# A change to a kernel

A Trainium2 kernel in raw Bass. Each change is traced through the code before it is run; then its result is given, and at the end why.

## The inputs

From the reference program:

~~~python
kernel_name = 'mk_gnn_preln_d2_gnn_r64_f4a013'
~~~

The reference program's inputs, by name, type and shape:

~~~text
x: float32 [100000, 48]
src: int32 [50000]
dst: int32 [50000]
edge_attr_40: float32 [50000, 40]
edge_weight: float32 [50000]
node_type_119: int32 [100000]
node_vec: float32 [100000]
L0_gnn_W1: float32 [48, 40]
L0_gnn_b1: float32 [48]
L0_gnn_W2: float32 [48, 48]
L0_gnn_b2: float32 [48]
L0_gnn_emb: float32 [119, 32]
L0_gnn_adaptW: float32 [32, 32]
L0_gnn_gamma: float32 [48]
L0_gnn_beta: float32 [48]
~~~

## The kernel

This version passes the check below. Parts that the changes do not touch are left out, as marked.

~~~python
from contextlib import ExitStack
import concourse.bass as bass
from concourse import mybir
F32 = mybir.dt.float32
I32 = mybir.dt.int32
BF16 = mybir.dt.bfloat16
ALU = mybir.AluOpType
ACT = mybir.ActivationFunctionType
AX = mybir.AxisListType.X
P = 128
N = 100000
H = 48
R = 40
NZ = 119
G = 32
J = 784
NP = P * J
NPACK = 3
JZ = 261
JN = JZ * NPACK
U = 7
C = 392
NB = C // U
E = C * P
GROUPS = (range(0, 4), range(4, 7))
MW = H + 2
JT = 28
NT = J // JT
CUTOFF = 6.0
EPS = 1e-5
PI = 3.141592653589793
ROUND = 12582912.0
assert NP >= N and P * JN >= N and NB % 2 == 0 and JT * NT == J and NT % 2 == 0
CSRC, CDST, ESRC, SPARE, BASE, CUT = range(6)
NF = 6
def in_pairs(eng, n, step, last_two=False):
    for r in range(3):
        step(0, r)
    pairs = (n - 1) // 2 - last_two
    with eng.Fori(1, pairs) as i:
        step(i, 1)
        step(i, 2)
    step(pairs, 1)
    if last_two:
        step(pairs, 2)
        step(pairs, 3)
SETUP = 38
CHAIN_X = 8
CHAIN_Y = 5
CHAIN_D = {"a": 6, "b": 4, "c": 5, 1: 2, 2: 2}
PAIRS = NT // 2
STORES = (3, 2, 1)
def landed(eng, i, r, s_sca):
    chunks = U * (r - 1)
    for q in range(2):
        eng.wait_ge(s_sca[q], (i * U + (chunks + 1 - q) // 2) * 16)
def half(i, r):
    return i + r // 2
def build(nc, xm, src_col, dst_col, w_col, src_row, dst_row, attrT, types, w1T, b1, w2T, b2, embT,
          adaptT, gamma, beta, out):
    ctx = ExitStack()
    with ctx:
        def sb(name, shape, dt=F32):
            return ctx.enter_context(nc.sbuf_tensor(name, shape, dt))
        def ps(name, shape, dt=F32):
            return ctx.enter_context(nc.psum_tensor(name, shape, dt))
        def sem(name):
            return ctx.enter_context(nc.semaphore(name))
        def dram(name, rows, width):
            return nc.dram_tensor(name, [rows, width], F32, kind="Internal").ap()
        sums = [[dram(f"sums{l}_{q}", NP + P, MW if l == 0 else H) for q in range(2)] for l in range(3)]
        gtab = [dram(f"gtab{l}", NP, H) for l in range(2)]
        x1tab = dram("x1tab", NP, H)
# ... lines 74 to 165 left out
        ones = sb("ones", [P, 2 * JT])
        assert 6 * C <= 2 * JT * H and 2 * U * P <= 2 * JT * H
        p_z = ps("p_z", [P, 2, 512])
        p_h = ps("p_h", [H, 512])
# ... lines 170 to 183 left out
        s_set = sem("s_set")
        s_nop = {e: sem(f"s_nop_{e}") for e in ("pool", "act", "dve", "pe", "sp")}
        s_row = [sem(f"s_row{q}") for q in range(2)]
        s_att = [sem(f"s_att{q}") for q in range(2)]
# ... lines 188 to 214 left out
        L = []
# ... lines 216 to 240 left out
        def hold(eng, name, s, v):
            eng.wait_ge(s, v)
            eng.nop().then_inc(s_nop[name], 1)
        def rows_of(table, n, t):
            w = n * table.shape[1]
            return table[0:NP, :].rearrange("(p j) f -> p (j f)", p=P)[:, bass.ds(t * w, w)]
        ZR = 56
        def zero_table(eng, table, done):
            view = table[0:NP, :].rearrange("(p j) f -> p (j f)", p=P)
            w = ZR * table.shape[1]
            for c in range(J // ZR):
                eng.dma_start(view[:, c * w:(c + 1) * w], zero[:, 0:w]).then_inc(done, 16)
            eng.dma_start(table[NP:NP + P, :], zero[:, 0:table.shape[1]]).then_inc(done, 16)
        ZD = 16 * (J // ZR + 1)
        ZS = J // (NB // 2)
        def zero_slice(eng, l, i):
            w = ZS * H
            eng.dma_start(sums[l][1][0:NP, :].rearrange("(p j) f -> p (j f)", p=P)[:, bass.ds(i * w, w)],
                          zero[:, 0:w]).then_inc(s_zeroed[l], 16)
        def pair_of(buf, w):
            return buf[:].rearrange("p q j f -> p (q j f)")[:, 0:2 * JT * w]
        @block.sync
        def _(sp):
            def dense_0():
                def load(i):
                    sp.dma_start(pair_of(dx, H + 1), rows_of(xm, 2 * JT, i)).then_inc(d_x[0][0], 16)
                    sp.dma_start(pair_of(da, MW), rows_of(sums[0][0], 2 * JT, i)).then_inc(d_a[0][0], 16)
                def store(i):
                    hold(sp, "sp", d_made[0], i + 1)
                    o = pair_of(do, H)
                    sp.dma_start(rows_of(gtab[0], 2 * JT, i), o).then_inc(d_out[0][0], 16)
                    sp.dma_start(rows_of(sums[1][0], 2 * JT, i), o).then_inc(d_out[0][0], 16)
                def store_x1(i):
                    hold(sp, "sp", d_y, i * 2 + 2)
                    sp.dma_start(rows_of(x1tab, 2 * JT, i), pair_of(dy, H)).then_inc(d_yout, 16)
                def turn(i):
                    hold(sp, "sp", d_used, i + 1)
                    hold(sp, "sp", d_deg, i * 2 + 2)
                    hold(sp, "sp", d_xb, i * 2 + 2)
                    hold(sp, "sp", d_st, i * 2 + 2)
                    load(i + 1)
                    if not isinstance(i, int):
                        store(i - 1)
                    store_x1(i)
# ... lines 285 to 293 left out
            def dense_12(l):
                def load(i, r):
                    q = r % 2
                    if l == 2:
                        sp.dma_start(pair_of((dh, dc)[q], H), rows_of(x1tab, 2 * JT, i * 2 + r)).then_inc(d_x[l][q], 16)
                    sp.dma_start(pair_of((da, dx)[q], H), rows_of(sums[l][0], 2 * JT, i * 2 + r)).then_inc(d_a[l][q], 16)
                def store(i, r):
                    q = r % 2
                    hold(sp, "sp", d_made[l], i * 2 + r + 1)
                    o = pair_of((do, dy)[q], H)
                    for table in ((gtab[1], sums[2][0]) if l == 1 else (out,)):
                        sp.dma_start(rows_of(table, 2 * JT, i * 2 + r), o).then_inc(d_out[l][q], 16)
                def turn(i, r):
                    store(i, r)
                    load(i, r + 2)
# ... lines 309 to 327 left out
            def load_batch(i, r):
                q = r % 2
                b = i * 2 + r
                cols = bass.ds(b * (U * P), U * P)
                sp.dma_start(srow[:, q, :], src_row[0:1, cols].to_broadcast([P, U * P])).then_inc(s_row[q], 16)
                sp.dma_start(drow[:, q, :], dst_row[0:1, cols].to_broadcast([P, U * P])).then_inc(s_row[q], 16)
            def load_att(i, r):
                q = r % 2
                sp.dma_start(att[:, q, :], attrT[:, bass.ds((i * 2 + r) * (U * P), U * P)]).then_inc(s_att[q], 16)
# ... lines 337 to 339 left out
            def prefetch(i, r):
                b = i * 2 + r
                hold(sp, "sp", s_same, b * U)
                load_batch(i, r + 1)
                hold(sp, "sp", s_hid, b * 2)
                load_att(i, r + 1)
            with sp.Fori(0, (NB - 2) // 2) as i:
                prefetch(i, 1)
                prefetch(i, 2)
                zero_slice(sp, 1, i)
            zero_slice(sp, 1, (NB - 2) // 2)
            for l in range(3):
                if l > 0:
                    t = L[l - 1]
                    def load_rows(i, r, t=t):
                        q = r % 2
                        cols = bass.ds((i * 2 + r) * (U * P), U * P)
                        sp.dma_start(srow[:, q, :], src_row[0:1, cols].to_broadcast([P, U * P])).then_inc(t["row"][q], 16)
                    if l == 1:
                        sp.wait_ge(s_same, NB * U)
                    else:
                        sp.wait_ge(L[0]["same"], NB)
                    load_rows(0, 0)
                    load_rows(0, 1)
                    with sp.Fori(0, (NB - 2) // 2) as i:
                        for r in (1, 2):
                            hold(sp, "sp", t["same"], i * 2 + r)
                            load_rows(i, r + 1)
                        if l == 1:
                            zero_slice(sp, 2, i)
                    if l == 1:
                        zero_slice(sp, 2, (NB - 2) // 2)
                sca = s_sca if l == 0 else L[l - 1]["sca"]
                for q in range(2):
                    sp.wait_ge(sca[q], 16 * C // 2)
                if l == 0:
                    dense_0()
                else:
                    dense_12(l)
        @block.gpsimd
        def _(pool):
            pool.iota(iota_f[:], [[1, JZ]], base=0, channel_multiplier=0,
                      allow_small_or_imprecise_dtypes=True).then_inc(s_iota, 1)
            pool.iota(iota_b[:], [[1, NZ]], base=0, channel_multiplier=0,
                      allow_small_or_imprecise_dtypes=True).then_inc(s_iota, 1)
            pool.iota(part[:], [[0, 1]], base=0, channel_multiplier=1,
                      allow_small_or_imprecise_dtypes=True).then_inc(s_iota, 1)
            pool.iota(ncentre[:], [[0, 1]], base=-(JN - 1) // 2, channel_multiplier=-JN,
                      allow_small_or_imprecise_dtypes=True).then_inc(s_iota, 1)
            pool.memset(upto[:], 1.0).then_inc(s_iota, 1)
            pool.memset(ident[:], 0.0).then_inc(s_iota, 1)
            pool.wait_ge(s_iota, 6)
            pool.affine_select(out=upto[:], in_=upto[:], compare_op=ALU.is_ge, fill=0.0, base=0,
                               pattern=[[-1, P]], channel_multiplier=1).then_inc(s_iota, 1)
            pool.affine_select(out=ident[:], in_=ident[:], compare_op=ALU.not_equal, fill=1.0, base=0,
                               pattern=[[-1, P]], channel_multiplier=1).then_inc(s_iota, 1)
            def edge_pass(table, width, dst_tables, s_gi, s_g, rows, s_si, s_sm, s_sc, rows_free, zeroed):
                def gather(q, k):
                    pool.indirect_dma_start(rows[:, q, k, :], None, table,
                                            bass.IndirectOffsetOnAxis(gidx[:, q, k:k + 1], 0)).then_inc(s_g[q], 16)
                def scatter(i, r, k):
                    c = U * r + k
                    q = c % 2
                    before_it = i * U + c // 2
                    if isinstance(before_it, int):
                        if before_it > 0:
                            pool.wait_ge(s_sc[q], 16 * before_it)
                    else:
                        hold(pool, "pool", s_sc[q], before_it * 16)
                    pool.indirect_dma_start(dst_tables[q], bass.IndirectOffsetOnAxis(scidx[:, r % 2, k:k + 1], 0),
                                            sm[:, r % 2, k, 0:width], None, compute_op=ALU.add).then_inc(s_sc[q], 16)
                def ready(i, r):
                    b = i * 2 + r
                    hold(pool, "pool", s_gi, b + 1)
                    s_free, per = rows_free
                    if isinstance(b, int):
                        if b >= 2:
                            hold(pool, "pool", s_free, (b - 1) * per)
                    else:
                        hold(pool, "pool", s_free, (b - 1) * per)
                def sums_ready(i, r):
                    b = i * 2 + r
                    hold(pool, "pool", s_sm, b + 1)
                    hold(pool, "pool", s_si, b + 1)
                def step(i, r):
                    ready(i, r)
                    for k in range(U):
                        gather(r % 2, k)
                        if k == 0:
                            sums_ready(i, r - 2)
                        scatter(i, r - 2, k)
                for r in range(2):
                    ready(0, r)
                    for k in range(U):
                        gather(r, k)
                for s, v in zeroed:
                    pool.wait_ge(s, v)
                step(0, 2)
                step(0, 3)
                with pool.Fori(1, (NB - 2) // 2) as i:
                    step(i, 2)
                    step(i, 3)
                for r in range(2):
                    sums_ready((NB - 2) // 2, r)
                    for k in range(U):
                        scatter((NB - 2) // 2, r, k)
            def accumulate(l):
                def step(i, r):
                    q = r % 2
                    hold(pool, "pool", d_a[l][q], (half(i, r) + 1) * 16)
                    for m in range(2):
                        pool.dma_start(pair_of((da, dx)[q], H)[:, m * JT * H:(m + 1) * JT * H],
                                       rows_of(sums[l][1], JT, i * 4 + (2 * r + m)),
                                       accum_op=ALU.add).then_inc(d_acc[l][q], 16)
                in_pairs(pool, PAIRS, step)
            def dense_0():
                def add_sums(i):
                    hold(pool, "pool", d_a[0][0], i * 16 + 16)
                    for m in range(2):
                        pool.dma_start(pair_of(da, MW)[:, m * JT * MW:(m + 1) * JT * MW],
                                       rows_of(sums[0][1], JT, i * 2 + m), accum_op=ALU.add).then_inc(d_acc[0][0], 16)
                def row_like(v):
                    return v.unsqueeze(1).to_broadcast([P, JT, H])
                def step(i, last=False):
                    for q in range(2):
                        pool.wait_ge(d_x[0][0], i * 16 + 16)
                        if not isinstance(i, int) or i > 0:
                            pool.wait_ge(d_y, i * 2)
                        pool.tensor_tensor(xb[:, q, :, :], dx[:, q, :, 0:H], row_like(bet[:]), ALU.add).then_inc(d_xb, 1)
                    for q in range(2):
                        pool.wait_ge(d_tot, i + 1)
                        if not isinstance(i, int) or i > 0:
                            pool.wait_ge(d_n, i * 2)
                        pool.tensor_tensor(st[:, q, :, :], da[:, q, :, 0:H],
                                           itot[:, q, :].unsqueeze(2).to_broadcast([P, JT, H]), ALU.mult).then_inc(d_st, 1)
                    for q in range(2):
                        pool.wait_ge(d_h, i * 2 + q + 1)
                        pool.wait_ge(d_st, i * 2 + q + 1)
                        pool.tensor_tensor(st[:, q, :, :], dh[:, q, :, :], st[:, q, :, :], ALU.add).then_inc(d_h2, 1)
                    if not last:
                        add_sums(i + 1)
                    for q in range(2):
                        pool.wait_ge(d_n, i * 2 + q + 1)
                        pool.tensor_tensor(dh[:, q, :, :], dh[:, q, :, :], row_like(gam[:]), ALU.mult).then_inc(d_gm, 1)
                    for q in range(2):
                        pool.wait_ge(d_gm, i * 2 + q + 1)
                        if not isinstance(i, int) or i > 0:
                            pool.wait_ge(d_yout, i * 16)
                            pool.wait_ge(d_made[0], i)
                        pool.tensor_tensor(dy[:, q, :, :], dh[:, q, :, :], xb[:, q, :, :], ALU.add).then_inc(d_y, 1)
                add_sums(0)
                step(0)
                with pool.Fori(1, PAIRS - 1) as i:
                    step(i)
                step(PAIRS - 1, last=True)
            edge_pass(xm, MW, sums[0], s_gidx, s_gat, xg, s_sidx, s_smc, s_sca, (s_msg, 1), [(s_zeroed[0], 2 * ZD)])
            for q in range(2):
                pool.wait_ge(s_sca[q], 16 * C // 2)
            dense_0()
            for l in (1, 2):
                t = L[l - 1]
                if l == 1:
                    pool.wait_ge(d_out[0][0], 32 * PAIRS)
                else:
                    for q in range(2):
                        pool.wait_ge(d_out[1][q], 16 * STORES[1] * PAIRS // 2)
                edge_pass(gtab[l - 1], H, sums[l], t["gidx"], t["gat"], gx, t["sidx"], t["smc"], t["sca"],
                          (t["sum"], 1), [(s_zeroed[l], 16 * (NB // 2) + 32)])
                for q in range(2):
                    pool.wait_ge(t["sca"][q], 16 * C // 2)
                accumulate(l)
        @block.scalar
        def _(act):
            act.dma_start(w1T_s[:], w1T).then_inc(s_const, 16)
            act.dma_start(b1_s[:], b1).then_inc(s_const, 16)
            act.dma_start(w2_s[0:H, :], w2T).then_inc(s_const, 16)
            act.dma_start(w2_s[H:H + 1, :], b2).then_inc(s_const, 16)
            act.dma_start(embT_s[:], embT).then_inc(s_const, 16)
            act.dma_start(adT_s[:], adaptT).then_inc(s_const, 16)
            act.dma_start(gam[:], gamma.to_broadcast([P, H])).then_inc(s_const, 16)
            act.dma_start(bet[:], beta.to_broadcast([P, H])).then_inc(s_const, 16)
            act.wait_ge(s_iota, 8)
            act.activation(identf[:], ident[:], ACT.Copy).then_inc(s_uc, 1)
            act.wait_ge(s_u, 1)
            act.activation(u_s[:], p_v[0:G, 0, 0:NZ], ACT.Copy).then_inc(s_uc, 1)
            act.wait_ge(s_u, 2)
            act.activation(tt_s[:], p_v[0:NZ, 1, 0:NZ], ACT.Copy).then_inc(s_uc, 1)
            act.wait_ge(s_arg, 1)
            act.activation(t1[:, 1, :], t1[:, 0, :], ACT.Sin, scale=PI / (2 * CUTOFF)).then_inc(s_sin, 1)
            def distances(i, r):
                q = r % 2
                b = i * 2 + r
                act.wait_ge(s_row[q], (half(i, r) + 1) * 32)
                if not isinstance(b, int) or b > 0:
                    act.wait_ge(s_mask, b * 2)
                for w, rows in enumerate((srow, drow)):
                    act.activation(dist[:, w, :], rows[:, q, :], ACT.Abs, bias=ncentre[:, 0:1]).then_inc(s_dist, 1)
            def hidden(i, r, m):
                b = i * 2 + r
                act.wait_ge(s_hid, b * 2 + m + 1)
                if m == 0 and (not isinstance(b, int) or b > 0):
                    act.wait_ge(s_gate, b)
                act.activation(hT[0:H, m * (U * P // 2):(m + 1) * (U * P // 2)], p_h[:, 0:U * P // 2],
                               ACT.Silu, bias=b1_s[:, 0:1]).then_inc(s_silu, 1)
            def messages(i, r):
                q = r % 2
                b = i * 2 + r
                first = isinstance(b, int) and b == 0
                act.wait_ge(s_tr, b + 1)
                if not first:
                    act.wait_ge(s_tv, b * 2)
                act.activation(ohT[:], p_t[:], ACT.Copy).then_inc(s_trc, 1)
                if not (isinstance(b, int) and b >= NB - 2):
                    distances(i, r + 2)
                act.wait_ge(s_nm, b + 1)
                for k in range(U):
                    last = act.activation(sq[:, k, :], xg[:, q, k, 0:H], ACT.Square, bias=nm[:, k:k + 1],
                                          accum_out=ss[:, k:k + 1])
                last.then_inc(s_ss, 1)
                act.wait_ge(s_ss, b * 2 + 1)
                act.activation(sd[:], ss[:], ACT.Sqrt, scale=1.0 / H, bias=epsc[:, 0:1]).then_inc(s_ss, 1)
                hidden(i, r, 0)
                act.wait_ge(s_nmr, b + 1)
                if not first:
                    act.wait_ge(s_msg, b)
                for k in range(U):
                    last = act.activation(hn[:, k, :], xg[:, q, k, 0:H], ACT.Relu, bias=nmr[:, k:k + 1],
                                          scale=rs[:, k:k + 1])
                last.then_inc(s_hn, 1)
                hidden(i, r, 1)
                copy_sums(i, r, s_sum, s_smc, s_sca, MW)
            def copy_sums(i, r, s_sum, s_smc, s_sca, w):
                b = i * 2 + r
                act.wait_ge(s_sum, b + 1)
                if not isinstance(b, int) or b >= 2:
                    landed(act, i, r, s_sca)
                act.activation(sm[:, r % 2, :, 0:w], p_s[:, :, 0:w], ACT.Copy).then_inc(s_smc, 1)
            act.wait_ge(s_iota, 8)
            act.wait_ge(s_const, 8 * 16)
            act.wait_ge(s_set, SETUP)
            distances(0, 0)
            distances(0, 1)
            in_pairs(act, NB, messages, last_two=True)
            def norm(m, i):
                for q in range(2):
                    act.wait_ge(d_req[m], i * 4 + q + 1)
                    act.activation(dq[:, q, :, :], dc[:, q, :, :], ACT.Square).then_inc(d_ans[m], 1)
                for q in range(2):
                    act.wait_ge(d_req[m], i * 4 + q + 3)
                    act.activation(rroot[:, q, :], rsq[:, q, :], ACT.Sqrt, scale=1.0 / H, bias=epsc[:, 0:1]).then_inc(d_ans[m], 1)
            def dense_step(i):
                norm("a", i)
                act.wait_ge(d_acc[0][0], i * 32 + 32)
                if not isinstance(i, int) or i > 0:
                    act.wait_ge(d_used, i)
                for q in range(2):
                    act.activation(rdeg[:, q, :], da[:, q, :, H + 1], ACT.Sqrt, bias=1.0).then_inc(d_deg, 1)
                if not isinstance(i, int) or i > 0:
                    norm("c", i - 1)
                norm("b", i)
            dense_step(0)
            with act.Fori(1, PAIRS) as i:
                dense_step(i)
            norm("c", PAIRS - 1)
            for l in (1, 2):
                t = L[l - 1]
                in_pairs(act, NB, lambda i, r: copy_sums(i, r, t["sum"], t["smc"], t["sca"], H))
        @block.tensor
        def _(pe):
            pe.wait_ge(s_const, 8 * 16)
            pe.matmul(p_v[0:G, 0, 0:NZ], adT_s[:], embT_s[:], start=True, stop=True).then_inc(s_u, 1)
            pe.wait_ge(s_uc, 2)
            pe.matmul(p_v[0:NZ, 1, 0:NZ], u_s[:], embT_s[:], start=True, stop=True).then_inc(s_u, 1)
            pe.wait_ge(s_uc, 3)
            pe.wait_ge(s_set, SETUP)
            def lookups(i, r, ks):
                b = i * 2 + r
                first = isinstance(b, int) and b == 0
                if 0 in ks:
                    pe.wait_ge(s_mask, b * 2 + 2)
                for k in ks:
                    for w in range(2):
                        if not (first and k == 0):
                            pe.wait_ge(s_zr, b * (2 * U) + 2 * k + w - 1)
                        for m in range(NPACK):
                            last = pe.matmul(p_z[:, w, 0:JZ], mask[:, r % 2, w, k * P:(k + 1) * P], ztab[:, m, :],
                                             start=(m == 0), stop=(m == NPACK - 1))
                        last.then_inc(s_zp, 1)
            def step(i, r, ahead=True):
                q = r % 2
                b = i * 2 + r
                first = isinstance(b, int) and b == 0
                def look(*ks):
                    if ahead:
                        lookups(i, r + 1, ks)
                hw = U * P // 2
                def hidden(m):
                    if not (first and m == 0):
                        hold(pe, "pe", s_silu, b * 2 + m)
                    pe.matmul(p_h[:, 0:hw], w1T_s[:], att[:, q, m * hw:(m + 1) * hw], start=True, stop=True).then_inc(s_hid, 1)
                look(0)
                pe.wait_ge(s_oh, b + 1)
                if not first:
                    pe.wait_ge(s_trc, b)
                for k in range(U):
                    last = pe.transpose(p_t[:, k * P:(k + 1) * P], oh[:, k, :], ident[:])
                last.then_inc(s_tr, 1)
                look(1)
                pe.wait_ge(s_trc, b + 1)
                for g, ks in enumerate(GROUPS):
                    if not first:
                        pe.wait_ge(s_ad, (b - 1) * U + ks[-1] + 1)
                    for k in ks:
                        for m in range(3):
                            last = pe.matmul(p_v[:, k, 0:NZ], ohT[:, k * P:(k + 1) * P], tt_b[:, m, :],
                                             start=(m == 0), stop=(m == 2))
                    last.then_inc(s_tv, 1)
                    look(2 + g)
                hold(pe, "pe", s_att[q], (half(i, r) + 1) * 16)
                hidden(0)
                look(4)
                look(5)
                hidden(1)
                look(6)
                pe.wait_ge(s_silu, b * 2 + 2)
                if not first:
                    pe.wait_ge(s_gru, b)
                for k in range(U):
                    last = pe.matmul(p_g[:, k, :], hT[:, k * P:(k + 1) * P], w2_s[:], start=True, stop=True)
                last.then_inc(s_gate, 1)
                sum_batch(i, r, msg, MW, s_msg, s_sum, s_smc)
            def sum_batch(i, r, rows, w, s_rows, s_sum, s_smc):
                b = i * 2 + r
                first = isinstance(b, int) and b == 0
                pe.wait_ge(s_rows, b + 1)
                if not first:
                    pe.wait_ge(s_smc, b)
                for k in range(U):
                    last = pe.matmul(p_s[:, k, 0:w], same[:, r % 2, k, :], rows[:, k, :], start=True, stop=True)
                last.then_inc(s_sum, 1)
            lookups(0, 0, range(U))
            in_pairs(pe, NB, lambda i, r: step(i, r, ahead=not (isinstance(i, int) and i * 2 + r == NB - 1)))
            for l in (1, 2):
                t = L[l - 1]
                def step(i, r):
                    q = r % 2
                    pe.wait_ge(t["gat"][q], (half(i, r) + 1) * (16 * U))
                    sum_batch(i, r, gx[:, q, :, :], H, t["same"], t["sum"], t["smc"])
                in_pairs(pe, NB, step)
        @block.vector
        def _(dve):
            dve.memset(zero[:], 0.0).then_inc(s_zero, 1)
            n = [0]
            def do_(ins):
                n[0] += 1
                ins.then_inc(s_set, 1)
                dve.wait_ge(s_set, n[0])
            do_(dve.memset(hT[:], 1.0))
            do_(dve.memset(msg[:], 1.0))
            do_(dve.memset(epsc[:], EPS))
            do_(dve.memset(ones[:], 1.0))
            dve.wait_ge(s_iota, 8)
            dve.wait_ge(s_cols, 64)
            dve.wait_ge(s_uc, 3)
            rest = tt_s[:]
            for m in range(3):
                do_(dve.tensor_copy(tt_b[:, m, :], rest))
                if m < 2:
                    do_(dve.tensor_tensor(tt_r[:, m, :], rest, tt_b[:, m, :], ALU.subtract))
                    rest = tt_r[:, m, :]
            do_(dve.tensor_scalar(t0[:, 0, :], wcol[:], 1.0 / (2 * CUTOFF), ROUND, ALU.mult, ALU.add))
            do_(dve.tensor_scalar(t0[:, 1, :], t0[:, 0, :], -ROUND, None, ALU.add))
            n[0] += 1
            dve.scalar_tensor_tensor(t1[:, 0, :], t0[:, 1, :], -2.0 * CUTOFF, wcol[:], ALU.mult, ALU.add).then_inc(s_arg, 1)
            n[0] -= 1
            for m in range(NPACK):
                do_(dve.tensor_scalar(ztab[:, m, :], ztab_i[:, m * JZ:(m + 1) * JZ], float(128 ** m), None, ALU.mult))
            do_(dve.tensor_copy(srcf[:], srci[:]))
            do_(dve.tensor_copy(ec[:, :, ESRC], srcf[:]))
            do_(dve.tensor_scalar(npp[:, 0:1], part[:], float(NP), None, ALU.add))
            do_(dve.tensor_scalar(ec[:, :, SPARE], srcf[:], -1.0, npp[:, 0:1], ALU.mult, ALU.add))
            do_(dve.tensor_tensor(ec[:, :, BASE], srcf[:], ec[:, :, SPARE], ALU.subtract))
            dve.wait_ge(s_sin, 1)
            do_(dve.tensor_tensor(t0[:, 0, :], t1[:, 1, :], t1[:, 1, :], ALU.mult))
            do_(dve.tensor_scalar(t0[:, 1, :], t0[:, 0, :], -1.0, 1.0, ALU.mult, ALU.add))
            do_(dve.scalar_tensor_tensor(ec[:, :, CUT], wcol[:], CUTOFF, t0[:, 1, :], ALU.is_lt, ALU.mult))
            for w, idx in enumerate((srci[:], dsti[:, 0:C])):
                do_(dve.tensor_scalar(t0[:, 0, :], idx, 0.5, 1.0 / JN, ALU.add, ALU.mult))
                do_(dve.tensor_scalar(t0[:, 1, :], t0[:, 0, :], -0.5, ROUND, ALU.add, ALU.add))
                do_(dve.tensor_scalar(t0[:, 0, :], t0[:, 1, :], -ROUND, None, ALU.add))
                do_(dve.scalar_tensor_tensor(t1[:, 0, :], t0[:, 0, :], -float(JN), idx, ALU.mult, ALU.add))
                do_(dve.tensor_scalar(t2[:, 0, :], t1[:, 0, :], float(JZ), None, ALU.is_ge))
                do_(dve.scalar_tensor_tensor(t2[:, 1, :], t1[:, 0, :], float(2 * JZ), t2[:, 0, :], ALU.is_ge, ALU.add))
                do_(dve.scalar_tensor_tensor(ec[:, :, CSRC + w], t2[:, 1, :], -float(JZ), t1[:, 0, :], ALU.mult, ALU.add))
                do_(dve.tensor_scalar(shi[:, :, w], t2[:, 1, :], 7.0, None, ALU.mult))
            for r in range(2):
                dve.tensor_copy(gidx[:, r, :], dsti[:, r * U:(r + 1) * U]).then_inc(s_gidx, 1)
            assert n[0] == SETUP, n[0]
            class Steps:
                def __init__(self, s, base):
                    self.s, self.base, self.n = s, base, 0
                def __call__(self, ins):
                    self.n += 1
                    ins.then_inc(self.s, 1)
                def done(self, k=None):
                    dve.wait_ge(self.s, self.base + (self.n if k is None else k))
            def masks(i, r, w):
                b = i * 2 + r
                dve.wait_ge(s_dist, b * 2 + w + 1)
                if not isinstance(b, int) or b >= 2:
                    dve.wait_ge(s_zp, (b - 1) * (2 * U))
                dve.tensor_scalar(mask[:, r % 2, w, :], dist[:, w, :], JN / 2, None, ALU.is_lt).then_inc(s_mask, 1)
            def step(i, r, types=True, messages=True):
                q = r % 2
                b = i * 2 + r
                first = isinstance(b, int) and b == 0
                c = b - 1
                q1 = (r - 1) % 2
                cx = Steps(s_chx, b * CHAIN_X)
                cy = Steps(s_chy, c * CHAIN_Y)
                cols = bass.ds(b * U, U)
                if types:
                    cx(dve.tensor_copy(bc[:], ec[:, cols, :]))
                    cx(dve.tensor_copy(bsh[:], shi[:, cols, :]))
                if messages:
                    hold(dve, "dve", s_gat[q1], (half(i, r - 1) + 1) * (16 * U))
                    cy(dve.reduce_sum(sx[:], xg[:, q1, :, 0:H], axis=AX))
                    cy.done()
                    dve.tensor_scalar(nm[:], sx[:], -1.0 / H, None, ALU.mult).then_inc(s_nm, 1)
                    if not (isinstance(b, int) and b == NB):
                        dve.tensor_copy(gidx[:, q1, :], dsti[:, bass.ds(b * U + U, U)]).then_inc(s_gidx, 1)
                def logit(k):
                    if k in (GROUPS[0][0], GROUPS[1][0]):
                        dve.wait_ge(s_tv, c * 2 + (1 if k == 0 else 2))
                    dve.scalar_tensor_tensor(junka[:, k, :], iota_f[:, 0:NZ], zfs[:, q1, k:k + 1], p_v[:, k, 0:NZ],
                                             ALU.is_equal, ALU.mult, accum_out=adap[:, k:k + 1]).then_inc(s_ad, 1)
                def factors():
                    dve.wait_ge(s_ss, c * 2 + 2)
                    cy(dve.reciprocal(rs[:], sd[:]))
                    cy(dve.tensor_tensor(cw[:], cut[:, q1, :], xg[:, q1, :, H], ALU.mult))
                    if not isinstance(b, int) or b >= 3:
                        landed(dve, i, r - 1, s_sca)
                        hold(dve, "dve", s_sidx, c)
                    dve.tensor_copy(scidx[:, q1, :], sidx[:, bass.ds(c * U, U)]).then_inc(s_sidx, 1)
                    cy.done(cy.n - 1)
                    dve.tensor_tensor(nmr[:], nm[:], rs[:], ALU.mult).then_inc(s_nmr, 1)
                if types:
                    dve.wait_ge(s_row[q], (half(i, r) + 1) * 32)
                    cx.done()
                    if not isinstance(b, int) or b >= 2:
                        dve.wait_ge(s_sum, b - 1)
                for k in range(U):
                    for w in range(2):
                        if types:
                            dve.wait_ge(s_zp, b * (2 * U) + 2 * k + w + 1)
                            dve.scalar_tensor_tensor(junk[:, w, :], iota_f[:], bc[:, k, w:w + 1], p_z[:, w, 0:JZ],
                                                     ALU.is_equal, ALU.mult, accum_out=zq[:, k, w:w + 1]).then_inc(s_zr, 1)
                        if messages and w == 0 and k >= 2:
                            logit(k - 2)
                        if types and w == 1:
                            dve.scalar_tensor_tensor(same[:, q, k, :], srow[:, q, k * P:(k + 1) * P],
                                                     bc[:, k, ESRC:ESRC + 1], upto[:], ALU.is_equal, ALU.mult,
                                                     accum_out=dup[:, k:k + 1]).then_inc(s_same, 1)
                    if messages and k == 4:
                        factors()
                    if types and k >= 5 and not (isinstance(b, int) and b == NB - 1):
                        masks(i, r + 1, k - 5)
                if messages:
                    logit(U - 2)
                if types:
                    dve.wait_ge(s_zr, (b + 1) * (2 * U))
                    cx(dve.tensor_copy(zi[:], zq[:]))
                    cx.done()
                if messages:
                    logit(U - 1)
                if types:
                    cx(dve.tensor_tensor(zi2[:], zi[:], bsh[:], ALU.logical_shift_right))
                    cx.done()
                if messages:
                    cy_ad = c * U + U
                    dve.wait_ge(s_ad, cy_ad)
                    dve.wait_ge(s_gate, c + 1)
                    dve.tensor_tensor(gg[:], p_g[:], adap[:].unsqueeze(2).to_broadcast([P, U, H]), ALU.add).then_inc(s_gru, 1)
                if types:
                    cx(dve.tensor_scalar(zi3[:], zi2[:], 127, None, ALU.bitwise_and))
                    cx.done()
                if messages:
                    dve.wait_ge(s_gru, c + 1)
                    cy(dve.tensor_tensor(gw[:], gg[:], cw[:].unsqueeze(2).to_broadcast([P, U, H]), ALU.mult))
                if types:
                    dve.tensor_copy(zfs[:, q, :], zi3[:, :, 0])
                    cx(dve.tensor_copy(zfd[:], zi3[:, :, 1]))
                if messages:
                    if not (isinstance(c, int) and c == 0):
                        dve.wait_ge(s_sum, c)
                    cy(dve.tensor_copy(msg[:, :, H], xg[:, q1, :, H]))
                    cy.done(cy.n - 1)
                    dve.wait_ge(s_hn, c + 1)
                    dve.tensor_tensor(msg[:, :, 0:H], hn[:], gw[:], ALU.mult).then_inc(s_msg, 1)
                    assert cy.n == CHAIN_Y, cy.n
                if types:
                    cx.done()
                    if not first:
                        dve.wait_ge(s_tr, b)
                    for k in range(U):
                        last = dve.tensor_scalar(oh[:, k, :], iota_b[:], zfd[:, k:k + 1], None, ALU.is_equal)
                    last.then_inc(s_oh, 1)
                    dve.tensor_copy(cut[:, q, :], bc[:, :, CUT])
                    dve.wait_ge(s_same, (b + 1) * U)
                    cx(dve.scalar_tensor_tensor(dupn[:], dup[:], 2.0, bc[:, :, SPARE], ALU.min, ALU.mult))
                    cx.done()
                    cx(dve.tensor_tensor(sidx[:, cols], dupn[:], bc[:, :, BASE], ALU.add))
                    cx.done()
                    assert cx.n == CHAIN_X, cx.n
            for w in range(2):
                masks(0, 0, w)
            step(0, 0, messages=False)
            for r in (1, 2):
                step(0, r)
            with dve.Fori(1, (NB - 1) // 2) as i:
                step(i, 1)
                step(i, 2)
            step((NB - 1) // 2, 1)
            step((NB - 1) // 2, 2, types=False)
            def wide(v):
                return v.unsqueeze(2).to_broadcast([P, JT, H])
            def deviation(m, i, rows, step):
                first = step.n
                for q in range(2):
                    step(dve.reduce_sum(rsum[:, q, :], rows(q), axis=AX))
                for q in range(2):
                    step.done(first + q + 1)
                    dve.scalar_tensor_tensor(dc[:, q, :, :], wide(rsum[:, q, :]), -1.0 / H, rows(q), ALU.mult,
                                             ALU.add).then_inc(d_req[m], 1)
                for q in range(2):
                    dve.wait_ge(d_ans[m], i * 4 + q + 1)
                    dve.reduce_sum(rsq[:, q, :], dq[:, q, :, :], axis=AX).then_inc(d_req[m], 1)
            def inverse(m, i, step):
                for q in range(2):
                    dve.wait_ge(d_ans[m], i * 4 + q + 3)
                    step(dve.reciprocal(rinv[m][:, q, :], rroot[:, q, :]))
            def stage_a(i):
                later = not isinstance(i, int) or i > 0
                step = Steps(d_ch["a"], i * CHAIN_D["a"])
                dve.wait_ge(d_x[0][0], i * 16 + 16)
                deviation("a", i, lambda q: dx[:, q, :, 0:H], step)
                dve.wait_ge(d_acc[0][0], i * 32 + 32)
                step(dve.tensor_scalar(rtot[:], da[:, :, :, H], 1e-8, None, ALU.max))
# ... lines 888 to 903 left out
            def stage_b(i):
                step = Steps(d_ch["b"], i * CHAIN_D["b"])
                dve.wait_ge(d_h2, i * 2 + 2)
                deviation("b", i, lambda q: st[:, q, :, :], step)
                inverse("b", i, step)
                for q in range(2):
                    step.done(step.n - 1 + q)
                    dve.tensor_tensor(dh[:, q, :, :], dc[:, q, :, :], wide(rinv["b"][:, q, :]), ALU.mult).then_inc(d_n, 1)
                assert step.n == CHAIN_D["b"], step.n
            def stage_c(i):
                step = Steps(d_ch["c"], i * CHAIN_D["c"])
                dve.wait_ge(d_y, i * 2 + 2)
                if not isinstance(i, int) or i > 0:
                    dve.wait_ge(d_out[0][0], i * 32)
                deviation("c", i, lambda q: dy[:, q, :, :], step)
                inverse("c", i, step)
                step.done()
# ... lines 921 to 935 left out
            def dense(l):
                def rows(buf):
                    return pair_of(buf, H).rearrange("p (j f) -> p j f", f=H)
                def wide2(v):
                    return v.unsqueeze(2).to_broadcast([P, 2 * JT, H])
                def pair(i, r):
# ... lines 942 to 953 left out
                    if l == 1:
                        step.done()
                        dve.tensor_tensor(rows((do, dy)[q]), rows((da, dx)[q]), wide2(fac2[:]), ALU.mult).then_inc(d_made[l], 1)
                    else:
                        step(dve.tensor_tensor(rows((dq, st)[q]), rows((da, dx)[q]), wide2(fac[:]), ALU.mult))
                        step.done()
                        dve.wait_ge(d_x[l][q], (half(i, r) + 1) * 16)
                        dve.tensor_tensor(rows((do, dy)[q]), rows((dq, st)[q]), rows((dh, dc)[q]), ALU.add).then_inc(d_made[l], 1)
                    assert step.n == CHAIN_D[l], step.n
                in_pairs(dve, PAIRS, pair)
            for l in (1, 2):
                t = L[l - 1]
                for r in range(2):
                    dve.tensor_copy(gidx[:, r, :], dsti[:, r * U:(r + 1) * U]).then_inc(t["gidx"], 1)
                def step(i, r):
                    q = r % 2
                    b = i * 2 + r
                    cols = bass.ds(b * U, U)
                    if not isinstance(b, int) or b > 0:
                        hold(dve, "dve", t["same"], b)
                    dve.tensor_copy(bc[:, :, 0], srcf[:, cols]).then_inc(t["stage"], 1)
                    dve.wait_ge(t["stage"], b + 1)
                    dve.wait_ge(t["row"][q], (half(i, r) + 1) * 16)
                    if not isinstance(b, int) or b >= 2:
                        dve.wait_ge(t["sum"], b - 1)
                    for k in range(U):
                        last = dve.tensor_scalar(same[:, q, k, :], srow[:, q, k * P:(k + 1) * P], bc[:, k, 0:1], None, ALU.is_equal)
                    last.then_inc(t["same"], 1)
                    if not isinstance(b, int) or b >= 2:
                        landed(dve, i, r, t["sca"])
                        hold(dve, "dve", t["sidx"], b)
                    dve.tensor_copy(scidx[:, q, :], sidx[:, cols]).then_inc(t["sidx"], 1)
                    if not (isinstance(b, int) and b == NB - 1):
                        hold(dve, "dve", t["gat"][q], (half(i, r) + 1) * (16 * U))
                        dve.tensor_copy(gidx[:, q, :], dsti[:, bass.ds(b * U + 2 * U, U)]).then_inc(t["gidx"], 1)
                in_pairs(dve, NB, step)
                dense(l)
def kernel(x, src, dst, edge_attr_40, edge_weight, node_type_119, node_vec, L0_gnn_W1, L0_gnn_b1, L0_gnn_W2,
# ... lines 992 to 995 left out
    def padded(a, n, fill=0):
        a = np.asarray(a)
        out = np.zeros((n,) + a.shape[1:], a.dtype)
        out[:a.shape[0]] = a
        if not isinstance(fill, int):
            out[a.shape[0]:] = fill
        return out
# ... lines 1003 to 1005 left out
    def by_chunk(a):
        return np.ascontiguousarray(a.reshape(C, P).T)
# ... lines 1008 to 1026 left out
    args = [nc.dram_tensor(k, a.shape, mybir.dt.from_np(a.dtype), kind="ExternalInput").ap() for k, a in arrays.items()]
    args.append(nc.dram_tensor("result", (NP, H), F32, kind="ExternalOutput").ap())
# ... lines 1029 to 1032 left out
~~~

## The check

Each version is built for the chip and then run in the instruction-level simulator with its race detector on. The run must end, and the outputs must be finite and agree with the reference within bounds. A version can fail by a data race, a semaphore race, a deadlock, NaN or inf, wrong values, a read of memory that it has not written, or a refusal by the build. The simulator fills memory that was never written with NaN and refuses most reads of bytes that still belong to an earlier tile.

## Change 1, to the kernel above

~~~diff
--- before.py
+++ after.py
@@ -559,6 +559,7 @@
                 act.wait_ge(s_ss, b * 2 + 1)
                 act.activation(sd[:], ss[:], ACT.Sqrt, scale=1.0 / H, bias=epsc[:, 0:1]).then_inc(s_ss, 1)
                 hidden(i, r, 0)
+                hidden(i, r, 1)
                 act.wait_ge(s_nmr, b + 1)
                 if not first:
                     act.wait_ge(s_msg, b)
@@ -566,7 +567,6 @@
                     last = act.activation(hn[:, k, :], xg[:, q, k, 0:H], ACT.Relu, bias=nmr[:, k:k + 1],
                                           scale=rs[:, k:k + 1])
                 last.then_inc(s_hn, 1)
-                hidden(i, r, 1)
                 copy_sums(i, r, s_sum, s_smc, s_sca, MW)
             def copy_sums(i, r, s_sum, s_smc, s_sca, w):
                 b = i * 2 + r
@@ -625,7 +625,7 @@
                             last = pe.matmul(p_z[:, w, 0:JZ], mask[:, r % 2, w, k * P:(k + 1) * P], ztab[:, m, :],
                                              start=(m == 0), stop=(m == NPACK - 1))
                         last.then_inc(s_zp, 1)
-            def step(i, r, ahead=True):
+            def step(i, r, ahead=True, further=True):
                 q = r % 2
                 b = i * 2 + r
                 first = isinstance(b, int) and b == 0
@@ -637,7 +637,6 @@
                     if not (first and m == 0):
                         hold(pe, "pe", s_silu, b * 2 + m)
                     pe.matmul(p_h[:, 0:hw], w1T_s[:], att[:, q, m * hw:(m + 1) * hw], start=True, stop=True).then_inc(s_hid, 1)
-                look(0)
                 pe.wait_ge(s_oh, b + 1)
                 if not first:
                     pe.wait_ge(s_trc, b)
@@ -658,15 +657,17 @@
                 hold(pe, "pe", s_att[q], (half(i, r) + 1) * 16)
                 hidden(0)
                 look(4)
+                hidden(1)
                 look(5)
-                hidden(1)
-                look(6)
                 pe.wait_ge(s_silu, b * 2 + 2)
                 if not first:
                     pe.wait_ge(s_gru, b)
                 for k in range(U):
                     last = pe.matmul(p_g[:, k, :], hT[:, k * P:(k + 1) * P], w2_s[:], start=True, stop=True)
                 last.then_inc(s_gate, 1)
+                look(6)
+                if further:
+                    lookups(i, r + 2, (0,))
                 sum_batch(i, r, msg, MW, s_msg, s_sum, s_smc)
             def sum_batch(i, r, rows, w, s_rows, s_sum, s_smc):
                 b = i * 2 + r
@@ -678,7 +679,12 @@
                     last = pe.matmul(p_s[:, k, 0:w], same[:, r % 2, k, :], rows[:, k, :], start=True, stop=True)
                 last.then_inc(s_sum, 1)
             lookups(0, 0, range(U))
-            in_pairs(pe, NB, lambda i, r: step(i, r, ahead=not (isinstance(i, int) and i * 2 + r == NB - 1)))
+            lookups(0, 1, (0,))
+            def step_or_last(i, r):
+                b = i * 2 + r
+                left = NB - 1 - b if isinstance(b, int) else 2
+                step(i, r, ahead=left >= 1, further=left >= 2)
+            in_pairs(pe, NB, step_or_last)
             for l in (1, 2):
                 t = L[l - 1]
                 def step(i, r):
~~~

### Trace

1. The diff, hunk by hunk.
 - ACT `messages`: `hidden(i, r, 1)` moves ahead of the `s_nmr` and `s_msg` waits and the Relu loop. It touches p_h, hT, s_hid, s_silu.
 - PE `step`: gains a parameter `further`.
 - PE `step`: `look(0)` is removed from its head.
 - PE `step`: `hidden(1)` moves ahead of `look(5)`. `look(6)` moves behind the p_g matmuls, and `lookups(i, r + 2, (0,))` is added before `sum_batch`. These touch p_z, mask, s_zp, s_zr, s_mask.
 - Prelude and driver: `lookups(0, 1, (0,))` is added, and `step_or_last` computes `left` and passes `ahead=left >= 1, further=left >= 2`.

2. ACT move. `hidden` with m=1 waits `s_hid` for 2b+2, and PE's `hidden(1)` holds on `s_silu` 2b+1, which ACT's `hidden(i, r, 0)` gives just before. The first half already waited `s_gate` b, so the hT readers of batch b-1 are finished. Could DVE be starved, since `s_hn` now comes later? DVE needs `s_hn` c+1 only near the end of its step. PE's `hidden(1)` needs only `look(4)` before it, whose highest wait is zr 14(b+1)+8 (k=3 complete). DVE's `logit` calls need `s_tv`, issued earlier by PE. No cycle forms here.

3. Prelude. `lookups(0, 1, (0,))` has b=1: it waits `s_mask` 4, then `s_zr` 13 and 14. DVE's `masks(0, 0, w)` gives 2, and `step(0, 0, messages=False)` makes `masks(0, 1, ·)` at k=5 and 6, giving 4. The distances for batch 1 come from ACT's `distances(0, 1)`, which waits `s_mask` 2. The 14 zr increments of batch 0 occur in the same DVE loop and need zp 1..14 from `lookups(0, 0, range(U))`. It closes.

4. A middle trip, b=10. PE issues batch 11's k=1..6, then batch 12's k=0. For the last it waits `s_mask` 26, then `s_zr` 167 and 168. DVE step 11 makes the masks of batch 12 at k=5 and 6, waiting `s_zp` 11·14=154, already passed. Before them, `factors` at k=4 waits `s_ss` 22, which ACT produces before its `hidden(10, 0)`. Does DVE step 11 need batch 10's sum, now issued later? Its wait is `s_sum, b - 1` = 10, meaning batches 0..9. Distances 12 come from ACT `messages` 10 before `s_nm`. No cycle.

5. Is the p_z rotation kept? Lookup number n=14b+2k+w waits zr ≥ n-1, so the reader of lookup n-2 in the same `w` is done. The lookups are still issued in batch and k order, so the zp totals that DVE expects stay aligned. Mask half b%2 is rewritten only after `s_zp` (b'-1)·14, covering batch b'-2. That closes the moved reads.

6. Does PE stop looking ahead in time? `in_pairs(pe, NB, step_or_last)` has NB = 392/7 = 56, so pairs = 55//2 = 27. Steps run with b=0,1,2, then the `Fori(1, 27)` body with r=1,2 covers b=3..54, then `step(27, 1)` is b=55.
 In `step_or_last`, `left = NB - 1 - b if isinstance(b, int) else 2`. Inside the Fori, `i` is not an int, so every trip gets left=2 and both flags true. The body is emitted once, so i=26, r=2 (b=54) also runs `lookups(i, r + 2, (0,))`, which is batch 56. Batches end at 55. For b=54 the true remainder is 1, and only `step(27, 1)` gets left=0.

7. What does that lookup wait on? `pe.wait_ge(s_mask, b * 2 + 2)` with b=56 asks for 114. The printed increments of `s_mask` are in `masks`: 2 from the initial pair, then 2 from each DVE step with `types` whose b is not the int 55. DVE steps 0..54 qualify, making batches 1..55: 110 more, 112 in total. DVE's `step((NB - 1) // 2, 1)` has b=55, skips `masks`, and the final step has `types=False`. So 114 is never reached.
 ACT shows the same boundary: it uses `last_two=True` so that b=54 becomes an int and `distances` is skipped there. PE's call does not pass it.

8. Consequences. PE stops in step 54 before `sum_batch` of batch 54. DVE step 55 completes its zr, since batch 55's k=0..6 were issued, but it waits `s_tr` 55 (given) and later `s_oh` work only; step 56 then waits on `s_gat` and `s_tv` 111, which belongs to PE step 55. Nothing releases PE.

9. Remaining places. PSUM placement of p_g, p_v, p_t and p_s lies in omitted lines; nothing printed shows a new conflict. The Trainium skill puts semaphores as the only synchronisation between engines, so PE has no other way past an unmet wait.

10. Weighing: the moves through b=53 close on `s_mask`, `s_zr` and `s_silu`. The one fault, certain on every schedule, is the batch-56 lookup demanding `s_mask` 114 when 112 is the final count. The forecast is a hang.

Verdict before the run: it deadlocks (chance of passing: 3 in 100).

### Result

The version deadlocked.

~~~text
DeadlockException: Deadlock detected!
simulate(): machine quiescent with 10 timeline(s) still parked — deadlock:
  The program has branches, so an instruction said to be still to come may never run.
  Core 0: PE is stuck at I-5195 (FusedRegOps, just before kernel.py:625): s_mask (Sem123) is 112 and must be >= 114. Everything found on this core that adds to it has run; DVE I-4116 (TensorScalarPtr, kernel.py:757) is the last in program order.
  Core 0: PL is stuck at I-752 (EventSemaphore, just before kernel.py:409): s_smc (Sem148) is 54 and must be >= 55. ACT I-2189 (Activation, kernel.py:576) would add 1, but comes 1 instruction after I-2188, where ACT is stuck; 1 more instruction would add to it.
  Core 0: DVE is stuck at I-4282 (TensorScalarPtr, kernel.py:780): s_tv (Sem132) is 110 and must be >= 111. PE I-2863 (Matmult, kernel.py:653) adds 1 on each pass of its loop, and PE is stuck in that loop at I-5195; 5 more instructions would add to it.
  Core 0: ACT is stuck at I-2188 (EventSemaphore, just before kernel.py:576): s_sum (Sem147) is 54 and must be >= 55. PE I-2990 (Matmult, kernel.py:679) adds 1 on each pass of its loop, and PE is stuck in that loop at I-5195; 2 more instructions would
~~~

## Trying a fix

Steps 6 and 7 found this fault: PE at I-5195 wants `s_mask` 114, batch 56's masks, while `s_mask` stays at 112. The repair must turn batch 54 into an int, so `left` is 1; `last_two=True`, as on ACT, does that and keeps every real look-ahead.

~~~diff
--- before.py
+++ after.py
@@ -685,5 +685,5 @@
                 left = NB - 1 - b if isinstance(b, int) else 2
                 step(i, r, ahead=left >= 1, further=left >= 2)
-            in_pairs(pe, NB, step_or_last)
+            in_pairs(pe, NB, step_or_last, last_two=True)
             for l in (1, 2):
                 t = L[l - 1]
~~~

`pairs` becomes 26, so the loop covers b=3..52 and steps 53, 54 and 55 are emitted with `left` 2, 1 and 0. The last lookup is batch 55, which asks for `s_mask` 112, the final count. Batch 55 as `(26, 3)` gives `half` 27 and `q` 1, as before. The new risk is small: a race in the reordered lookups that the hang hid, though the p_z and mask waits close by count. Chance of passing: 92 in 100.

The patched version passed the check.

The run confirms that the batch-56 lookup was the fault and reports no race in the reordered code; it does not prove any moved hunk alone, and the patched version was not run on a chip. The patch cures the fault: the surplus lookup is no longer emitted, and no wait is added or loosened. No lookup of a real batch is given up.

## Why change 1 failed

The rule is that a wait needs as many increments as it asks for; it comes from the code's own counts. Before the change PE looked one batch ahead, so the loop's last trip, b = 54, looked up batch 55, which exists, and the peeled b = 55 was an int and got `ahead` false. One peeled step was enough for a reach of one batch. A chip would hang too: the Trainium skill's page on debugging hangs lists unsatisfiable semaphore waits as a cause.

The trace in hindsight. The forecast of a hang was right. Steps 6 and 7 decided it. Step 8's `s_tv` 111 is also DVE's parked wait. Its word "only" for DVE step 55 is false: that step also handles the messages of batch 54 and waits for `s_gate` 55, `s_sum` 54 and `s_hn` 55, among others. These counts are reached before PE stops or without PE, so the forecast is unchanged. The failing run got as far as step 54 with no reported race, and the patched version, which keeps the moves, passed; both support the closings of steps 2 to 5. Step 9 left PSUM placement to omitted lines; the passing run reported no conflict there, which settles it for the simulator only.

To carry over. When a pipelined loop is made to look one batch further ahead, evaluate the last-trip guard as the emitted loop body sees it: a symbolic index takes the default flag, so the peeled tail must cover every trip whose flag differs. Count the producer's increments against the farthest lookahead wait.
